# A change to a kernel

A Trainium2 kernel in raw Bass. Each change is traced through the code before it is run; then its result is given, and at the end why.

## The inputs

The reference program's inputs, by name, type and shape:

~~~text
x: float32 [6250, 256]
src: int32 [100000]
dst: int32 [100000]
L0_gnn_W: float32 [4, 64, 256]
L0_gnn_att: float32 [4, 128]
L0_mix_Wqkv: float32 [256, 768]
L0_mix_Wout: float32 [256, 256]
L0_mix_gamma: float32 [256]
L0_ffn_W_gat: float32 [256, 16]
L0_ffn_att_src: float32 [4, 4]
L0_ffn_att_dst: float32 [4, 4]
L0_ffn_b_gat: float32 [16]
L0_ffn_ln_gamma: float32 [16]
L0_ffn_ln_beta: float32 [16]
L0_ffn_W1: float32 [4, 256, 512]
L0_ffn_b1: float32 [4, 512]
L0_ffn_W2: float32 [4, 512, 256]
L0_ffn_b2: float32 [4, 256]
L0_ffn_edge_index: int32 [2, 131072]
~~~

## The kernel

This version passes the check below. Parts that the changes do not touch are left out, as marked.

~~~python
from contextlib import ExitStack
import concourse.bass as bass
from concourse import mybir
P = 128
N = 6250
NT = (N + P - 1) // P
NPAD = NT * P
LAST = N - (NT - 1) * P
D = 256
H = 4
EPS = 1e-5
NEG = -1.0e30
NOWHERE = 1 << 20
HIS = 64
MIX_HEADS, MIX_DIM = 8, 32
EXPERTS, HIDDEN = 4, 512
FFN_BLOCK = 7
F32 = mybir.dt.float32
BF16 = mybir.dt.bfloat16
FP16 = mybir.dt.float16
I32 = mybir.dt.int32
ALU = mybir.AluOpType
ACT = mybir.ActivationFunctionType
AX = mybir.AxisListType.X
class Graph:
    def __init__(self, name, edges, width, chunk, cols, slope):
        self.name, self.edges, self.width, self.chunk, self.cols, self.slope = name, edges, width, chunk, cols, slope
        self.per_head = cols // H
        self.chunks = width // chunk
        self.row = cols + H
        self.state = cols + 2 * H
        assert width % chunk == 0 and self.chunks % 2 == 0 and P * width >= edges
GNN = Graph("gnn", 100000, 784, 14, 256, 0.01)
FFN = Graph("ffn", 131072, 1024, 16, 16, 0.2)
SORT_BLOCKS = P
SORT_TILES = FFN.width // P
PUT_TILES = 2
def first(i):
    return isinstance(i, int) and i == 0
def in_pairs(eng, count, step):
    for s in range(2):
        step(s, 0, s)
    with eng.Fori(1, count // 2) as i:
        for s in range(2):
# ... lines 45 to 50 stand in the diff
    return ap.unsqueeze(2).to_broadcast([P, H, per_head])
class Kernel:
    def __init__(self, nc, io):
        self.nc, self.io = nc, io
        self.keep = ExitStack()
        self.scratch, self.sems = {}, {}
        self.part = "all"
    def sb(self, stack, name, shape, dt=F32):
        return stack.enter_context(self.nc.sbuf_tensor(f"{self.part}_{name}", list(shape), dt))
    def several(self, stack, name, *shapes):
        sizes = [1] * len(shapes)
        for n, shape in enumerate(shapes):
            for d in shape[1:]:
                sizes[n] *= d
        whole, at, views = self.sb(stack, name, [P, sum(sizes)]), 0, []
        for shape, size in zip(shapes, sizes):
            view = whole[0:shape[0], at:at + size]
            if len(shape) == 3:
                view = view.rearrange("p (a b) -> p a b", b=shape[2])
            elif len(shape) == 4:
                view = view.rearrange("p (a b c) -> p a b c", b=shape[2], c=shape[3])
            views.append(view)
            at += size
        return views
    def ps(self, stack, name, shape, dt=F32):
        return stack.enter_context(self.nc.psum_tensor(f"{self.part}_{name}", list(shape), dt))
    def sem(self, stack, name):
        sem = self.nc.alloc_semaphore(f"{self.part}_{name}")
        if stack not in self.sems:
            self.sems[stack] = []
            stack.callback(self.clear_sems, stack)
        self.sems[stack].append(sem)
        return sem
    def clear_sems(self, stack):
        self.nc.clear_and_free_semaphores(self.sems.pop(stack))
        self.nc.all_engine_barrier()
    def dram(self, name, shape, dt=F32):
        t = self.nc.dram_tensor(name, list(shape), dt, kind="Internal").ap()
        self.scratch[name] = t
        return t
    def setup(self):
        nc, io, keep = self.nc, self.io, self.keep
        self.ident = self.sb(keep, "ident", [P, P])
        self.ones = self.sb(keep, "ones", [P, P])
        self.below = self.sb(keep, "below", [P, P])
        self.ed = {g.name: self.sb(keep, f"ed_{g.name}", [P, NT, H]) for g in (GNN, FFN)}
        self.seg_at = {g.name: self.sb(keep, f"seg_at_{g.name}", [P, NT + 1], I32) for g in (GNN, FFN)}
        self.end_at = {g.name: self.sb(keep, f"end_at_{g.name}", [P, NT + 7], I32) for g in (GNN, FFN)}
        self.carry_at = {g.name: self.sb(keep, f"carry_at_{g.name}", [P, NT + 7], I32) for g in (GNN, FFN)}
        self.base_ffn = self.sb(keep, "base_ffn", [P, HIS])
        self.edge_src = {g.name: self.sb(keep, f"src_{g.name}", [P, g.width + 2 * g.chunk], I32)
                         for g in (GNN, FFN)}
        self.row_dram = {"gnn": self.dram("gnn_rows", [NPAD, GNN.row]), "ffn": self.dram("ffn_rows", [NPAD, FFN.row])}
        self.qkv_dram = self.dram("qkv", [NPAD, 3 * D])
        self.seg_dram = {g.name: self.dram(f"seg_{g.name}", [P * g.width, 1 + H]) for g in (GNN, FFN)}
        self.state_dram = {g.name: self.dram(f"state_{g.name}", [P * g.width, g.state]) for g in (GNN, FFN)}
        self.carry_dram = {g.name: self.dram(f"carry_{g.name}", [P, g.state]) for g in (GNN, FFN)}
        self.lo_dram = self.dram("dst_lo", [P, FFN.width], I32)
# ... lines 109 to 144 left out
    def segments(self, g, dst):
# ... lines 146 to 149 left out
        with ExitStack() as here:
# ... lines 151 to 202 left out
            def _(pe):
                def step(n, i, s):
                    pe.wait_ge(hot, n + 1)
                    for u in range(U):
                        mm = pe.matmul(hist[:, :], oh_lo[:, s, u, :], oh_hi[:, s, u, :],
                                       start=(first(n) and u == 0), stop=False, skip_group_check=True)
                    mm.then_inc(counted, 1)
                in_pairs(pe, groups, step)
# ... lines 211 to 214 left out
            def _(dve):
# ... lines 216 to 227 left out
                def step(n, i, s):
                    if not first(i):
                        dve.wait_ge(counted, n - 1)
                    for out, part, size in ((oh_lo, lo, P), (oh_hi, hi, HIS)):
                        ins = dve.tensor_tensor(out[:, s, :, :], iota[:, 0:size].unsqueeze(1).to_broadcast([P, U, size]),
                                                part[:, bass.ds(n * U, U)].unsqueeze(2).to_broadcast([P, U, size]),
                                                ALU.is_equal)
                    ins.then_inc(hot, 1)
                in_pairs(dve, groups, step)
# ... lines 237 to 288 left out
    def norm_stats(self, stack):
# ... lines 290 to 292 left out
        with ExitStack() as here:
# ... lines 294 to 303 left out
            def _(dve):
                dve.memset(eps[:, :], EPS)
                with dve.Fori(0, NT // 7) as i:
                    for u in range(7):
                        dve.bn_stats(st[:, u, :], self.X[:, bass.ds(i * 7 + u, 1), :].rearrange("p a d -> p (a d)"))
# ... lines 309 to 312 left out
                    dve.tensor_copy(mv[:, bass.ds(i * 7, 7), :], mv7[:, :, :])
# ... lines 314 to 322 left out
    def project(self):
# ... lines 324 to 326 left out
        with ExitStack() as here:
            mean, rstd = self.norm_stats(here)
            w_rows = self.sb(here, "w_rows", [P, 2, D])
            att = self.sb(here, "att", [P, 2, 2 * H])
            wz = self.sb(here, "wz", [P, 2, D + 2 * H])
            wqkv = self.sb(here, "wqkv", [P, 2, 3 * D])
            (xn, xt) = self.several(
                here, "turned_rows",
                [P, 2, D],
                [P, 2, 2, P])
            (z_row, qkv, km) = self.several(
                here, "kmax_parts",
                [P, 2, D + 2 * H],
                [P, 2, 3 * D],
                [P, D])
            kcol = self.sb(here, "kcol", [P, 2])
            kdiag = self.sb(here, "kdiag", [P, 2, P])
            tp = self.ps(here, "tp", [P, 2, 512])
            pz, pqk = self.ps(here, "pz", [P, 2, 512]), self.ps(here, "pqk", [P, 2, 512])
            pv = self.ps(here, "pv", [P, 2, 512])
            names = ("att_clear", "w_loaded", "w_turned", "w_ready", "xn_ready", "turned", "xt_ready", "projected",
                     "z_evac", "qk_evac", "km_ready", "k_turned", "k_diag", "k_spread")
            (att_clear, w_loaded, w_turned, w_ready, xn_ready, turned, xt_ready, projected,
             z_evac, qk_evac, km_ready, k_turned, k_diag, k_spread) = (self.sem(here, n) for n in names)
            z_out = [self.sem(here, f"z_out{s}") for s in range(2)]
            qkv_out = [self.sem(here, f"qkv_out{s}") for s in range(2)]
            block = here.enter_context(nc.Block())
            @block.sync
            def _(sp):
                sp.dma_start(w_rows[:, :, :], io["L0_gnn_W"].rearrange("h o i -> (h o) i").rearrange("(k p) i -> p k i", p=P)) \
                  .then_inc(w_loaded, 16)
                sp.dma_start(wqkv[:, :, :], io["L0_mix_Wqkv"].rearrange("(k p) c -> p k c", p=P)).then_inc(w_loaded, 16)
                sp.wait_ge(att_clear, 1)
                for h in range(H):
                    rows = slice(64 * (h % 2), 64 * (h % 2) + 64)
                    for side in range(2):
                        sp.dma_start(att[rows, h // 2, side * H + h:side * H + h + 1],
                                     io["L0_gnn_att"][h, 64 * side:64 * side + 64].rearrange("(o a) -> o a", a=1)) \
                          .then_inc(w_loaded, 16)
                sp.wait_ge(w_loaded, 160)
                def store(t, i, s):
                    sp.wait_ge(z_evac, t + 1)
                    sp.dma_start(self.row_dram["gnn"][bass.ds(t * P, P), :], z_row[:, s, 0:GNN.row]).then_inc(z_out[s], 16)
                    sp.wait_ge(qk_evac, t + 1)
                    sp.dma_start(self.qkv_dram[bass.ds(t * P, P), :], qkv[:, s, :]).then_inc(qkv_out[s], 16)
                in_pairs(sp, NT, store)
                for s in range(2):
                    sp.wait_ge(z_out[s], 16 * ((NT + 1 - s) // 2))
                    sp.wait_ge(qkv_out[s], 16 * ((NT + 1 - s) // 2))
            @block.tensor
            def _(pe):
                pe.wait_ge(w_loaded, 160)
                for k in range(2):
                    for r in range(2):
                        pe.transpose(pz[:, k, r * P:(r + 1) * P], w_rows[:, r, k * P:(k + 1) * P], ident[:, :])
                for k in range(2):
                    for r in range(2):
                        mm = pe.matmul(pqk[:, k, 0:2 * H], w_rows[:, r, k * P:(k + 1) * P], att[:, r, :],
# ... lines 385 to 397 stand in the diff
                        pe.wait_ge(qk_evac, t - 1)
                    for k in range(2):
                        pe.matmul(pz[:, s, 0:D + 2 * H], xt[:, s, k, :], wz[:, k, :], start=(k == 0), stop=(k == 1))
                    for k in range(2):
                        pe.matmul(pqk[:, s, :], xt[:, s, k, :], wqkv[:, k, 0:2 * D], start=(k == 0), stop=(k == 1))
# ... lines 403 to 409 stand in the diff
                mm.then_inc(k_turned, 1)
                pe.wait_ge(k_diag, 1)
                pe.wait_ge(z_evac, NT)
                for k in range(2):
                    mm = pe.matmul(pz[:, 0, k * P:(k + 1) * P], ones[:, :], kdiag[:, k, :], start=True, stop=True)
                mm.then_inc(k_spread, 1)
            @block.scalar
            def _(act):
                act.wait_ge(w_turned, 1)
                for k in range(2):
# ... lines 420 to 430 stand in the diff
                        act.wait_ge(qkv_out[s], i * 16)
                    act.activation(z_row[:, s, :], pz[:, s, 0:D + 2 * H], ACT.Copy)
# ... lines 433 to 449 stand in the diff
                        dve.wait_ge(qkv_out[s], i * 16)
# ... lines 451 to 457 stand in the diff
                dve.tensor_reduce(kcol[:, :], tp[:, :, 0:P], AX, ALU.max)
                dve.drain()
                for k in range(2):
                    ins = dve.tensor_scalar(kdiag[:, k, :], ident[:, :], kcol[:, k:k + 1], None, ALU.mult)
                ins.then_inc(k_diag, 1)
                dve.wait_ge(k_spread, 1)
                dve.tensor_copy(kmax[:, :], pz[:, 0, 0:D])
    def mix(self, room):
        nc, io = self.nc, self.io
        ident, ones, kmax = self.ident, self.ones, self.kmax
        SCALE = MIX_DIM ** -0.5
        G = 7
        groups = NT // G
        assert groups * G == NT
        out = room.rearrange("p k n -> p (k n)").rearrange("p (t d) -> p t d", d=D)
        with ExitStack() as here:
            (loaded, made, wout, gamma, bmask, ctx, rden, cw, qt, mx, sm, st, mv, mv7, std, eps) = self.several(
                here, "mix_parts",
                [P, 2, G * 2 * D],
                [P, 2, G * D],
                [P, 2, D],
                [P, D],
                [P, P],
                [P, 2, P],
                [P, 2],
                [P, 2, D],
                [P, 2, D],
                [P, 2, G * MIX_HEADS],
                [P, 2, G * MIX_HEADS],
                [P, G, 6],
                [P, NT, 2],
                [P, G, 2],
                [P, NT],
                [P, 1])
            pc = [self.ps(here, f"pc{j}", [P, 512]) for j in range(2)]
            pd = [self.ps(here, f"pd{j}", [P, 512]) for j in range(2)]
            pt, pm = self.ps(here, "pt", [P, 2, 512]), self.ps(here, "pm", [P, 2, 512])
            names = ("w_loaded", "shifted", "k_exp", "summed", "ctx_ready", "cw_made", "cw_ready", "q_shifted", "q_exp",
                     "q_ready", "q_turned", "qt_ready", "mixed", "mix_evac", "var_ready", "std_ready")
            (w_loaded, shifted, k_exp, summed, ctx_ready, cw_made, cw_ready, q_shifted, q_exp,
             q_ready, q_turned, qt_ready, mixed, mix_evac, var_ready, std_ready) = (self.sem(here, n) for n in names)
            kv_in = [self.sem(here, f"kv_in{s}") for s in range(2)]
            q_in = [self.sem(here, f"q_in{s}") for s in range(2)]
            block = here.enter_context(nc.Block())
            def kv(s):
                return loaded[:, s, :].rearrange("p (t d) -> p t d", d=2 * D)
            def tiles(tensor, s):
                return tensor[:, s, :].rearrange("p (t d) -> p t d", d=D)
            def q(s):
                return loaded[:, s, 0:G * D]
            def rows_of(g):
                return bass.ds(g * (G * P), G * P)
            def row(tensor, t):
                return tensor[:, bass.ds(t, 1), :].rearrange("p a d -> p (a d)")
            @block.sync
            def _(sp):
                sp.dma_start(wout[:, :, :], io["L0_mix_Wout"].rearrange("(k p) c -> p k c", p=P)).then_inc(w_loaded, 16)
                sp.dma_start(gamma[:, :], io["L0_mix_gamma"].partition_broadcast(P)).then_inc(w_loaded, 16)
                def load_kv(g, i, s):
                    if not first(i):
# ... lines 518 to 520 left out
                in_pairs(sp, groups, load_kv)
                def load_q(g, i, s):
                    if first(i):
# ... lines 524 to 528 left out
                in_pairs(sp, groups, load_q)
            @block.tensor
            def _(pe):
                def context(g, i, s):
                    pe.wait_ge(k_exp, g + 1)
                    for u in range(G):
                        head = first(g) and u == 0
# ... lines 536 to 544 left out
                in_pairs(pe, groups, context)
# ... lines 546 to 551 left out
                def rows_out(g, i, s):
                    def turn(u):
                        for j in range(2):
                            mm = pe.transpose(pt[:, (s + u) % 2, j * P:(j + 1) * P], tiles(made, s)[:, u, j * P:(j + 1) * P],
                                              ident[:, :])
                        mm.then_inc(q_turned, 1)
                    pe.wait_ge(q_ready, g + 1)
                    turn(0)
                    for u in range(G):
                        t, slot = g * G + u, (s + u) % 2
                        if u < G - 1:
                            turn(u + 1)
                        pe.wait_ge(qt_ready, t + 1)
                        if not (first(g) and u < 2):
# ... lines 566 to 570 left out
                in_pairs(pe, groups, rows_out)
            @block.scalar
            def _(act):
# ... lines 574 to 576 left out
                in_pairs(act, groups, exp_k)
                def copies(g, s):
                    for u in range(G):
                        t, slot = g * G + u, (s + u) % 2
                        act.wait_ge(q_turned, t + 1)
                        if not (first(g) and u < 2):
                            act.wait_ge(mixed, t - 1)
                        act.activation(qt[:, slot, :], pt[:, slot, 0:D], ACT.Copy).then_inc(qt_ready, 1)
                        act.wait_ge(mixed, t + 1)
                        act.activation(row(out, t), pm[:, slot, 0:D], ACT.Copy).then_inc(mix_evac, 1)
                def step(g, i, s):
                    act.wait_ge(q_shifted, g + 1)
                    act.activation(made[:, s, :], made[:, s, :], ACT.Exp).then_inc(q_exp, 1)
                    if not first(g):
                        copies(g - 1, 1 - s)
                in_pairs(act, groups, step)
# ... lines 593 to 596 left out
            def _(dve):
# ... lines 598 to 603 left out
                def shift_k(g, i, s):
                    dve.wait_ge(kv_in[s], i * 16 + 16)
                    if not first(i):
# ... lines 607 to 609 left out
                in_pairs(dve, groups, shift_k)
# ... lines 611 to 624 left out
                def shift_q(g, i, s):
# ... lines 626 to 628 left out
                    if not first(i):
# ... lines 630 to 640 left out
                def stats(g):
# ... lines 642 to 648 left out
                    dve.tensor_copy(mv[:, bass.ds(g * G, G), :], mv7[:, :, :])
                    dve.drain()
                def step(g, i, s):
                    shift_q(g, i, s)
                    if not first(g):
                        normalise_q(g - 1, 1 - s)
                    if not first(i):
                        stats(g - 2)
                in_pairs(dve, groups, step)
# ... lines 658 to 665 left out
                with dve.Fori(0, groups) as g:
                    for u in range(G):
                        t = g * G + u
                        dve.tensor_scalar(row(out, t), row(out, t), mv[:, bass.ds(t, 1), 0], std[:, bass.ds(t, 1)],
                                          ALU.subtract, ALU.mult)
                    dve.drain()
                    block7 = out[:, bass.ds(g * G, G), :]
                    dve.tensor_tensor(block7, block7, gamma[:, :].unsqueeze(1).to_broadcast([P, G, D]), ALU.mult)
                    dve.drain()
                    x7 = self.X[:, bass.ds(g * G, G), :]
                    dve.tensor_tensor(x7, x7, block7, ALU.add)
    def sort_columns(self, stack):
# ... lines 678 to 685 left out
        with ExitStack() as here:
            raw, rawf = self.sb(here, "raw", [P, W], I32), self.sb(here, "rawf", [P, W])
            di, hif = self.sb(here, "di", [P, W], I32), self.sb(here, "hif", [P, W])
            tp = self.ps(here, "tp", [P, 2, 512])
# ... lines 690 to 698 left out
            def _(pe):
                for n in range(2):
                    pe.wait_ge(raw_ready, n + 1)
                    for j in range(T):
                        mm = pe.transpose(tp[:, j // 4, (j % 4) * P:(j % 4 + 1) * P], rawf[:, j * P:(j + 1) * P], ident[:, :])
                    mm.then_inc(raw_turned, 1)
            @block.vector
            def _(dve):
                turned = tp[:, :, :].rearrange(flat)
# ... lines 708 to 732 left out
    def sort_parts(self, stack):
# ... lines 734 to 738 left out
        iota_w, iota_b, iota_p, earlier = self.iota_w, self.iota_b, self.iota_p, self.earlier
# ... lines 740 to 752 left out
        S, Q = T - PUT_TILES, PUT_TILES
# ... lines 754 to 766 left out
        class Steps:
            def sp_load(sp, b, i, s):
                if not first(i):
                    sp.wait_ge(hot, b - 1)
                sp.dma_start(row_d[:, s, :], dst[bass.ds(b * W, W)].partition_broadcast(P)).then_inc(rows_in[s], 16)
                sp.dma_start(row_lo[:, s, :], self.lo_dram[bass.ds(b, 1), :].rearrange("a w -> (a w)")
                             .partition_broadcast(P)).then_inc(rows_in[s], 16)
            def dve_prepare(dve, b, i, s):
                dve.drain()
                dve.wait_ge(rows_in[s], i * 32 + 32)
                if not first(i):
                    dve.wait_ge(looked_up, b * T - T)
                dve.tensor_scalar(oht[:, s, :], row_lo[:, s, :], iota_p[:, 0:1], None, ALU.is_equal)
                for out, part, size in ((oh_lo, lo, P), (oh_hi, hi, HIS)):
                    dve.tensor_tensor(out[:, s, :, :], iota_b[:, 0:size].unsqueeze(1).to_broadcast([P, T, size]),
                                      part[:, :, bass.ds(b, 1)].to_broadcast([P, T, size]), ALU.is_equal)
                for j in range(T):
                    ins = dve.scalar_tensor_tensor(equal[:, j, :], row_d[:, s, j * P:(j + 1) * P], dcol[:, j, bass.ds(b, 1)],
# ... lines 785 to 797 left out
            def act_tables(act, b):
                for j in range(T):
                    act.wait_ge(table_next, b * T + (j + 1))
                    act.activation(free_sb[:, j % 2, :], free[:, 0:HIS], ACT.Copy).then_inc(table_ready, 1)
            def dve_positions(dve, b, s, turn):
# ... lines 803 to 808 left out
                if not first(turn):
                    dve.wait_ge(scattered[s], turn * (16 * S))
                dve.tensor_tensor(away_at[:, s, :], slot[:, s, Q:T], intra[:, s, Q:T], ALU.add)
                dve.tensor_tensor(away_src[:, s, :], src_lo[:, Q:T, bass.ds(b, 1)].rearrange("p t b -> p (t b)"),
                                  src_hi[:, Q:T, bass.ds(b, 1)].rearrange("p t b -> p (t b)"), ALU.add) \
# ... lines 814 to 821 left out
                if not first(turn):
                    dve.wait_ge(put_done[s], turn)
# ... lines 824 to 827 left out
            def act_sources(act, b, s):
                for n in range(Q):
                    act.wait_ge(hot_w, b * Q + (n + 1))
                    act.activation(put_hi[:, s * Q + n, :], oh_p[:, s * Q + n, :], ACT.Copy, scale=src_hi[:, n, bass.ds(b, 1)])
                    act.activation(put_lo[:, s * Q + n, :], oh_p[:, s * Q + n, :], ACT.Copy, scale=src_lo[:, n, bass.ds(b, 1)]) \
# ... lines 833 to 945 left out
    def chunk_parts(self, g, stack, fin, finm):
        W, T, C, R, S, K = g.width, g.chunk, g.cols, g.row, g.state, g.per_head
# ... lines 948 to 965 left out
        class Steps:
# ... lines 967 to 981 left out
            def dve_logits(dve, c, i, s):
                at = bass.ds(c * T, T)
# ... lines 984 to 986 left out
                if not first(i):
# ... lines 988 to 1009 left out
            def dve_weigh(dve, c, s):
# ... lines 1011 to 1017 left out
                dve.tensor_copy(idx[:, s, :], src[:, bass.ds((c + 2) * T, T)]).then_inc(idx_ready, 1)
# ... lines 1019 to 1024 left out
            def act_rows(act, c, i, s):
                act.wait_ge(scanned, c + 1)
                if not first(i):
                    act.wait_ge(stored[s], i * 16)
                act.activation(rows[:, s, :, 0:C + H].rearrange("p t c -> p c t"), y[:, s, :, 1:T + 1], ACT.Copy)
                act.activation(rows[:, s, :, C + H:S].rearrange("p t h -> p h t"), m[:, s, :, 1:T + 1], ACT.Copy) \
                   .then_inc(rows_ready, 1)
            def sp_store(sp, c, s):
                sp.wait_ge(rows_ready, c + 1)
                sp.dma_start(by_part[:, bass.ds(c * T, T), :], rows[:, s, :, :]).then_inc(stored[s], 16)
# ... lines 1035 to 1043 left out
        C, S, K = g.cols, g.state, g.per_head
# ... lines 1045 to 1144 left out
        both = GNN.chunks // 2 - 1
# ... lines 1146 to 1277 left out
    def ffn_and_experts(self, fin, finm, xt_all):
# ... lines 1279 to 1286 left out
        with ExitStack() as here:
# ... lines 1288 to 1301 left out
            def walk(eng, step, rest):
                for e in range(EXPERTS):
                    step(0, e, e)
                with eng.Fori(1, blocks) as b:
                    for e in range(EXPERTS):
                        step(b, e, b * EXPERTS + e)
                if rest is not None:
                    with eng.Fori(blocks * EXPERTS, pairs) as i:
                        rest(i)
            @block.gpsimd
            def _(pool):
                bound = pool.to_reg(NPAD - 1)
                in_pairs(pool, FFN.chunks, lambda c, i, s: edge.pool_gather(pool, bound, c, s))
            @block.sync
            def _(sp):
# ... lines 1317 to 1323 left out
                def step(b, e, q):
                    edge.sp_store(sp, q * 2, 0)
                    edge.sp_store(sp, q * 2 + 1, 1)
                    sp.wait_ge(out_used, q * B + B)
                    sp.dma_start(by_tile[:, bass.ds(b * B, B), e, :], yrow[:, e % 2, :, :]).then_inc(y_out[e % 2], 16)
# ... lines 1329 to 1331 left out
                walk(sp, step, rest)
# ... lines 1333 to 1336 left out
            def _(pe):
                pe.wait_ge(w_loaded, 16 * EXPERTS * (3 + FT))
                def step(b, e, q):
                    for f in range(FT):
                        for half in range(2):
                            n = f * 2 + half
                            if not (begun(q, e) and n < 4):
                                pe.wait_ge(hid_ready, q * EH + (n - 3))
                            for k in range(2):
                                mm = pe.matmul(ph[:, n % 4, 0:HALF], w1[:, e, k, f * P:(f + 1) * P],
                                               xt_all[:, k, bass.ds(b * (B * P) + half * HALF, HALF)],
                                               start=(k == 0), stop=(k == 1))
                            mm.then_inc(hid_made, 1)
                    pe.wait_ge(hid_ready, q * EH + EH)
                    for t in range(B):
                        slot = (e * B + t) % 4
                        if not (begun(q, e) and t < 4):
                            pe.wait_ge(out_used, q * B + (t - 3))
                        pe.matmul(po[:, slot, 0:D], self.ones[0:1, :], b2[:, e, :], start=True, stop=False)
                        for f in range(FT):
                            mm = pe.matmul(po[:, slot, 0:D], hid[:, f, t * P:(t + 1) * P], w2[:, e, f, :],
                                           start=False, stop=(f == FT - 1))
                        mm.then_inc(out_made, 1)
                walk(pe, step, None)
            @block.scalar
            def _(act):
# ... lines 1363 to 1366 left out
                def step(b, e, q):
                    chunk(q * 2, q, 0)
                    if not begun(q, e):
                        act.wait_ge(out_made, q * B)
                    for f in range(FT):
                        for half in range(2):
                            n = f * 2 + half
                            act.wait_ge(hid_made, q * EH + (n + 1))
                            act.activation(hid[:, f, half * HALF:(half + 1) * HALF], ph[:, n % 4, 0:HALF],
                                           ACT.Gelu, bias=b1[:, e, f:f + 1]).then_inc(hid_ready, 1)
                    chunk(q * 2 + 1, q, 1)
# ... lines 1378 to 1380 left out
                walk(act, step, rest)
            @block.vector
            def _(dve):
# ... lines 1384 to 1388 left out
                def step(b, e, q):
                    chunk(q * 2, q, 0)
                    chunk(q * 2 + 1, q, 1)
                    if not (isinstance(q, int) and q < 2):
                        dve.wait_ge(y_out[e % 2], (b * (EXPERTS // 2) + e // 2) * 16)
                    for t in range(B):
                        dve.wait_ge(out_made, q * B + (t + 1))
                        dve.tensor_copy(yrow[:, e % 2, t, :], po[:, (e * B + t) % 4, 0:D]).then_inc(out_used, 1)
# ... lines 1397 to 1399 left out
                walk(dve, step, rest)
# ... lines 1401 to 1445 left out
    def gather_nodes(self, g, own=None, agg=None):
        nc = self.nc
        C, S, K = g.cols, g.state, g.per_head
# ... lines 1449 to 1452 left out
        with ExitStack() as here:
# ... lines 1454 to 1468 left out
            def _(pool):
# ... lines 1470 to 1478 left out
                in_pairs(pool, groups, gather)
            @block.scalar
            def _(act):
                def step(q, i, s):
                    act.wait_ge(shift_ready, q + 1)
                    flat = d[:, s, 0:parts, :, :].rearrange("p a g h -> p (a g h)")
                    act.activation(flat, flat, ACT.Exp).then_inc(exp_ready, 1)
                in_pairs(act, groups, step)
            @block.vector
            def _(dve):
                def prefill(q, s):
                    dve.memset(st[:, s, :, :, 0:C + H], 0.0)
                    dve.memset(st[:, s, :, :, C + H:S], NEG)
                    dve.tensor_copy(idx[:, s, 0, :], self.end_at[g.name][:, bass.ds(q * G, G)])
                    dve.tensor_copy(idx[:, s, 1, :], self.carry_at[g.name][:, bass.ds(q * G, G)]).then_inc(ready, 1)
# ... lines 1494 to 1499 left out
                def step(q, i, s):
                    at = bass.ds(q * G, G)
                    dve.drain()
                    dve.wait_ge(got[s], (i + 1) * (32 * G))
                    m0, m1 = st[:, s, :, 0, C + H:S], st[:, s, :, 1, C + H:S]
                    dve.tensor_tensor(mstar[:, :, :], m0, m1, ALU.max)
                    dve.drain()
                    if own is not None:
                        own_m = own[1][:, at, :]
                        dve.tensor_tensor(mstar[:, :, :], mstar[:, :, :], own_m, ALU.max)
                        dve.drain()
                        dve.tensor_tensor(d[:, s, 2, :, :], own_m, mstar[:, :, :], ALU.subtract)
                    dve.tensor_tensor(d[:, s, 0, :, :], m0, mstar[:, :, :], ALU.subtract)
                    dve.tensor_tensor(d[:, s, 1, :, :], m1, mstar[:, :, :], ALU.subtract)
                    dve.drain()
                    dve.sem_inc(shift_ready, 1)
                    dve.wait_ge(exp_ready, q + 1)
                    dve.tensor_tensor(by_head(ya[:, :, :]), by_head(st[:, s, :, 0, 0:C]), over_head(d[:, s, 0, :, :]), ALU.mult)
                    dve.tensor_tensor(by_head(yb[:, :, :]), by_head(st[:, s, :, 1, 0:C]), over_head(d[:, s, 1, :, :]), ALU.mult)
                    dve.tensor_tensor(den[:, :, :], st[:, s, :, 0, C:C + H], d[:, s, 0, :, :], ALU.mult)
                    dve.tensor_tensor(den2[:, :, :], st[:, s, :, 1, C:C + H], d[:, s, 1, :, :], ALU.mult)
                    dve.drain()
                    if not (isinstance(q, int) and q >= groups - 2):
                        prefill(q + 2, s)
                    dve.tensor_tensor(ya[:, :, :], ya[:, :, :], yb[:, :, :], ALU.add)
                    dve.tensor_tensor(den[:, :, :], den[:, :, :], den2[:, :, :], ALU.add)
                    dve.drain()
                    if own is not None:
                        dve.tensor_tensor(by_head(yb[:, :, :]), by_head(own[0][:, at, :]), over_head(d[:, s, 2, :, :]), ALU.mult)
                        dve.tensor_tensor(den[:, :, :], den[:, :, :], d[:, s, 2, :, :], ALU.add)
                        dve.drain()
                        dve.tensor_tensor(ya[:, :, :], ya[:, :, :], yb[:, :, :], ALU.add)
                        dve.tensor_scalar(den[:, :, :], den[:, :, :], 1e-16, None, ALU.add)
                    else:
                        dve.tensor_scalar(den[:, :, :], den[:, :, :], 1e-16, None, ALU.max)
                    dve.drain()
                    dve.reciprocal(den[:, :, :], den[:, :, :])
                    dve.drain()
                    if own is None:
                        dve.tensor_tensor(by_head(ya[:, :, :]), by_head(ya[:, :, :]), over_head(den[:, :, :]), ALU.mult)
                        dve.drain()
                        dve.tensor_tensor(self.X[:, at, :], self.X[:, at, :], ya[:, :, :], ALU.add)
                    else:
                        dve.tensor_tensor(by_head(agg[:, at, :]), by_head(ya[:, :, :]), over_head(den[:, :, :]), ALU.mult)
                in_pairs(dve, groups, step)
    def project_ffn(self, own_h, own_m, xt_all):
        nc, io = self.nc, self.io
        C = FFN.cols
        ident = self.ident
        with ExitStack() as here:
            mean, rstd = self.norm_stats(here)
            att = self.sb(here, "att", [C, 2 * H])
            w = self.sb(here, "w_ffn", [P, 2, C + 2 * H])
            wt = self.sb(here, "w_turned_sb", [C, 2, P])
            (xn, xt, rows, own) = self.several(
                here, "row_parts",
                [P, 2, D],
                [P, 2, 2, P],
                [P, 2, C + 2 * H],
                [P, NT, H])
            tp, pz, pw = self.ps(here, "tp", [P, 2, 512]), self.ps(here, "pz", [P, 2, 512]), self.ps(here, "pw", [P, 512])
            names = ("att_clear", "w_loaded", "w_turned", "wt_ready", "w_made", "w_ready", "xn_ready", "turned", "xt_ready",
                     "projected", "evac")
            (att_clear, w_loaded, w_turned, wt_ready, w_made, w_ready, xn_ready, turned, xt_ready, projected, evac) = \
                (self.sem(here, n) for n in names)
            stored = [self.sem(here, f"stored{s}") for s in range(2)]
            block = here.enter_context(nc.Block())
            @block.sync
            def _(sp):
                sp.dma_start(w[:, :, 0:C], io["L0_ffn_W_gat"].rearrange("(k p) c -> p k c", p=P)).then_inc(w_loaded, 16)
                sp.wait_ge(att_clear, 1)
                for side, name in enumerate(("L0_ffn_att_src", "L0_ffn_att_dst")):
                    for h in range(H):
                        sp.dma_start(att[h * EXPERTS:(h + 1) * EXPERTS, side * H + h:side * H + h + 1],
                                     io[name][h, :].rearrange("(e a) -> e a", a=1)).then_inc(w_loaded, 16)
                sp.wait_ge(w_loaded, 144)
                def store(t, i, s):
                    sp.wait_ge(evac, t + 1)
                    sp.dma_start(self.row_dram["ffn"][bass.ds(t * P, P), :], rows[:, s, 0:FFN.row]).then_inc(stored[s], 16)
                in_pairs(sp, NT, store)
                for s in range(2):
                    sp.wait_ge(stored[s], 16 * ((NT + 1 - s) // 2))
            @block.tensor
            def _(pe):
                pe.wait_ge(w_loaded, 144)
                for k in range(2):
                    mm = pe.transpose(tp[0:C, k, 0:P], w[:, k, 0:C], ident[:, :])
                mm.then_inc(w_turned, 1)
                pe.wait_ge(wt_ready, 1)
                for k in range(2):
# ... lines 1590 to 1609 stand in the diff
                for k in range(2):
                    ins = act.activation(wt[:, k, :], tp[0:C, k, 0:P], ACT.Copy)
                ins.then_inc(wt_ready, 1)
                act.wait_ge(w_made, 1)
# ... lines 1614 to 1625 stand in the diff
                    act.activation(rows[:, s, :], pz[:, s, 0:C + 2 * H], ACT.Copy)
                    flat = "p a h -> p (a h)"
                    act.activation(own_h[:, bass.ds(t, 1), :].rearrange(flat), pz[:, s, 0:C], ACT.Copy)
# ... lines 1629 to 1635 stand in the diff
                def step(t, i, s):
                    if not first(i):
                        dve.wait_ge(turned, t - 1)
                    dve.tensor_scalar(xn[:, s, :], self.X[:, bass.ds(t, 1), :].rearrange("p a d -> p (a d)"),
                                      mean[:, bass.ds(t, 1)], rstd[:, bass.ds(t, 1)], ALU.subtract, ALU.mult) \
                       .then_inc(xn_ready, 1)
                in_pairs(dve, NT, step)
                dve.wait_ge(evac, NT)
                dve.tensor_tensor(own[:, :, :], own[:, :, :], self.ed["ffn"][:, :, :], ALU.add)
                dve.drain()
                dve.scalar_tensor_tensor(own_m[:, :, :], own[:, :, :], FFN.slope, own[:, :, :], ALU.mult, ALU.max)
    def route(self, agg, gate):
        nc, io = self.nc, self.io
        C = FFN.cols
        with ExitStack() as here:
            (par, y, sq, mean, var, std, eps, sc, rank, cmp, tops, is_top, ex, ws) = self.several(
                here, "route_parts",
                [P, 3, C],
                [P, NT, C],
                [P, NT, C],
                [P, NT],
                [P, NT],
                [P, NT],
                [P, 1],
                [P, NT, EXPERTS],
                [P, NT, EXPERTS],
                [P, NT, EXPERTS],
                [P, 2, NT],
                [P, 2, NT, EXPERTS],
                [P, NT],
                [P, 2, NT])
            par_in, var_ready, std_ready, diff_ready, ex_ready = \
                (self.sem(here, n) for n in ("par_in", "var_ready", "std_ready", "diff_ready", "ex_ready"))
            block = here.enter_context(nc.Block())
            @block.sync
            def _(sp):
                for n, name in enumerate(("L0_ffn_b_gat", "L0_ffn_ln_gamma", "L0_ffn_ln_beta")):
                    sp.dma_start(par[:, n, :], io[name].partition_broadcast(P)).then_inc(par_in, 16)
            @block.scalar
            def _(act):
                act.wait_ge(var_ready, 1)
                act.activation(std[:, :], var[:, :], ACT.Sqrt, bias=eps[:, 0:1], scale=1.0 / C).then_inc(std_ready, 1)
                act.wait_ge(diff_ready, 1)
                act.activation(ex[:, :], ex[:, :], ACT.Exp).then_inc(ex_ready, 1)
            @block.vector
            def _(dve):
                def op(call, *args):
                    call(*args)
                    dve.drain()
                def over_nodes(ap):
                    return ap.unsqueeze(1).to_broadcast([P, NT, C])
                def over(ap, n):
                    return ap.unsqueeze(2).to_broadcast([P, NT, n])
                dve.memset(eps[:, :], EPS)
                dve.wait_ge(par_in, 48)
                op(dve.tensor_tensor, y[:, :, :], agg[:, 0:NT, :], over_nodes(par[:, 0, :]), ALU.add)
                op(dve.tensor_reduce, mean[:, :], y[:, :, :], AX, ALU.add)
# ... lines 1693 to 1732 left out
    def run(self, out):
        def begin(part):
            self.part = part
        with self.keep:
# ... lines 1737 to 1757 left out
            with ExitStack() as later:
# ... lines 1759 to 1765 left out
                xt_all = self.sb(later, "xt_all", [P, 2, NPAD])
                with ExitStack() as with_x:
# ... lines 1768 to 1770 left out
                    self.mix(xt_all)
# ... lines 1772 to 1774 left out
                    self.project_ffn(own_h, own_m, xt_all)
                    begin("x_stored")
                    self.store_x()
                with ExitStack() as mine:
# ... lines 1779 to 1782 left out
                    self.ffn_and_experts(fin, finm, xt_all)
# ... lines 1784 to 1809 left out
~~~

## The check

Each version is built for the chip and then run in the instruction-level simulator with its race detector on. The run must end, and the outputs must be finite and agree with the reference within bounds. A version can fail by a data race, a semaphore race, a deadlock, NaN or inf, wrong values, a read of memory that it has not written, or a refusal by the build. The simulator fills memory that was never written with NaN and refuses most reads of bytes that still belong to an earlier tile.

## Change 1, to the kernel above

~~~diff
--- before.py
+++ after.py
@@ -45,6 +45,13 @@
             step(i * 2 + s, i, s)
     if count % 2:
         step(count - 1, count // 2, 0)
+def in_two_stages(eng, count, front, back):
+    def step(t, i, s):
+        front(t, i, s)
+        if not first(t):
+            back(t - 1, i - 1 if s == 0 else i, 1 - s)
+    in_pairs(eng, count, step)
+    back(count - 1, (count - 1) // 2, (count - 1) % 2)
 def tile_rows(t):
     return LAST if isinstance(t, int) and t == NT - 1 else P
 def heads(ap, per_head):
@@ -385,13 +392,14 @@
                                        start=(r == 0), stop=(r == 1))
                 mm.then_inc(w_turned, 1)
                 pe.wait_ge(w_ready, 1)
-                def step(t, i, s):
+                def turn(t, i, s):
                     pe.wait_ge(xn_ready, t + 1)
                     if not first(i):
                         pe.wait_ge(xt_ready, t - 1)
                     for k in range(2):
                         mm = pe.transpose(tp[:, s, k * P:(k + 1) * P], xn[:, s, k * P:(k + 1) * P], ident[:, :])
                     mm.then_inc(turned, 1)
+                def products(t, i, s):
                     pe.wait_ge(xt_ready, t + 1)
                     if not first(i):
                         pe.wait_ge(z_evac, t - 1)
@@ -403,7 +411,7 @@
                     for k in range(2):
                         mm = pe.matmul(pv[:, s, 0:D], xt[:, s, k, :], wqkv[:, k, 2 * D:3 * D], start=(k == 0), stop=(k == 1))
                     mm.then_inc(projected, 1)
-                in_pairs(pe, NT, step)
+                in_two_stages(pe, NT, turn, products)
                 pe.wait_ge(km_ready, 1)
                 for k in range(2):
                     mm = pe.transpose(tp[:, k, 0:P], km[:, k * P:(k + 1) * P], ident[:, :])
@@ -420,11 +428,12 @@
                     act.activation(wz[:, k, 0:D], pz[:, k, 0:D], ACT.Copy)
                     ins = act.activation(wz[:, k, D:D + 2 * H], pqk[:, k, 0:2 * H], ACT.Copy)
                 ins.then_inc(w_ready, 1)
-                def step(t, i, s):
+                def copy_turned(t, i, s):
                     act.wait_ge(turned, t + 1)
                     if not first(i):
                         act.wait_ge(projected, t - 1)
                     act.activation(xt[:, s, :, :].rearrange("p k n -> p (k n)"), tp[:, s, 0:D], ACT.Copy).then_inc(xt_ready, 1)
+                def copy_products(t, i, s):
                     act.wait_ge(projected, t + 1)
                     if not first(i):
                         act.wait_ge(z_out[s], i * 16)
@@ -433,17 +442,18 @@
                     act.activation(self.ed["gnn"][:, bass.ds(t, 1), :].rearrange("p a h -> p (a h)"),
                                    pz[:, s, D + H:D + 2 * H], ACT.Copy)
                     act.activation(qkv[:, s, 2 * D:3 * D], pv[:, s, 0:D], ACT.Copy).then_inc(z_evac, 1)
-                in_pairs(act, NT, step)
+                in_two_stages(act, NT, copy_turned, copy_products)
             @block.vector
             def _(dve):
                 dve.memset(att[:, :, :], 0.0).then_inc(att_clear, 1)
                 dve.memset(km[:, :], NEG)
-                def step(t, i, s):
+                def normalise(t, i, s):
                     if not first(i):
                         dve.wait_ge(turned, t - 1)
                     dve.tensor_scalar(xn[:, s, :], self.X[:, bass.ds(t, 1), :].rearrange("p a d -> p (a d)"),
                                       mean[:, bass.ds(t, 1)], rstd[:, bass.ds(t, 1)], ALU.subtract, ALU.mult) \
                        .then_inc(xn_ready, 1)
+                def take_products(t, i, s):
                     dve.drain()
                     dve.wait_ge(projected, t + 1)
                     if not first(i):
@@ -451,7 +461,7 @@
                     rows = tile_rows(t)
                     dve.tensor_tensor(km[0:rows, :], km[0:rows, :], pqk[0:rows, s, D:2 * D], ALU.max)
                     dve.tensor_copy(qkv[:, s, 0:2 * D], pqk[:, s, :]).then_inc(qk_evac, 1)
-                in_pairs(dve, NT, step)
+                in_two_stages(dve, NT, normalise, take_products)
                 dve.drain()
                 dve.sem_inc(km_ready, 1)
                 dve.wait_ge(k_turned, 1)
@@ -1590,20 +1600,21 @@
                     mm = pe.matmul(pw[:, k * 2 * H:(k + 1) * 2 * H], wt[:, k, :], att[:, :], start=True, stop=True)
                 mm.then_inc(w_made, 1)
                 pe.wait_ge(w_ready, 1)
-                def step(t, i, s):
+                def turn(t, i, s):
                     pe.wait_ge(xn_ready, t + 1)
                     if not first(i):
                         pe.wait_ge(xt_ready, t - 1)
                     for k in range(2):
                         mm = pe.transpose(tp[:, s, k * P:(k + 1) * P], xn[:, s, k * P:(k + 1) * P], ident[:, :])
                     mm.then_inc(turned, 1)
+                def products(t, i, s):
                     pe.wait_ge(xt_ready, t + 1)
                     if not first(i):
                         pe.wait_ge(evac, t - 1)
                     for k in range(2):
                         mm = pe.matmul(pz[:, s, 0:C + 2 * H], xt[:, s, k, :], w[:, k, :], start=(k == 0), stop=(k == 1))
                     mm.then_inc(projected, 1)
-                in_pairs(pe, NT, step)
+                in_two_stages(pe, NT, turn, products)
             @block.scalar
             def _(act):
                 act.wait_ge(w_turned, 1)
@@ -1614,12 +1625,13 @@
                 for k in range(2):
                     ins = act.activation(w[:, k, C:C + 2 * H], pw[:, k * 2 * H:(k + 1) * 2 * H], ACT.Copy)
                 ins.then_inc(w_ready, 1)
-                def step(t, i, s):
+                def copy_turned(t, i, s):
                     act.wait_ge(turned, t + 1)
                     if not first(i):
                         act.wait_ge(projected, t - 1)
+                    act.activation(xt_all[:, :, bass.ds(t * P, P)], tp[:, s, 0:D].rearrange("p (k n) -> p k n", k=2), ACT.Copy)
                     act.activation(xt[:, s, :, :].rearrange("p k n -> p (k n)"), tp[:, s, 0:D], ACT.Copy).then_inc(xt_ready, 1)
-                    act.activation(xt_all[:, :, bass.ds(t * P, P)], tp[:, s, 0:D].rearrange("p (k n) -> p k n", k=2), ACT.Copy)
+                def copy_products(t, i, s):
                     act.wait_ge(projected, t + 1)
                     if not first(i):
                         act.wait_ge(stored[s], i * 16)
@@ -1629,7 +1641,7 @@
                     act.activation(own[:, bass.ds(t, 1), :].rearrange(flat), pz[:, s, C:C + H], ACT.Copy)
                     act.activation(self.ed["ffn"][:, bass.ds(t, 1), :].rearrange(flat), pz[:, s, C + H:C + 2 * H], ACT.Copy) \
                        .then_inc(evac, 1)
-                in_pairs(act, NT, step)
+                in_two_stages(act, NT, copy_turned, copy_products)
             @block.vector
             def _(dve):
                 dve.memset(att[:, :], 0.0).then_inc(att_clear, 1)
~~~

### Trace

1. The hunks in order.
 - New helper `in_two_stages`: calls `front(t)`, then `back(t-1)`, and one last `back`.
 - project PE: `step` split into `turn` (xn, `tp`, `turned`) and `products` (xt, `pz`, `pqk`, `pv`, `projected`).
 - project ACT: split into `copy_turned` (`tp`, xt, `xt_ready`) and `copy_products` (`z_row`, `ed`, `qkv`, `z_evac`).
 - project DVE: split into `normalise` (xn, `xn_ready`) and `take_products` (`km`, `qkv`, `qk_evac`).
 - project_ffn PE: the same split, with `evac`.
 - project_ffn ACT: the same split, and the `xt_all` copy moves ahead of the xt copy that carries `xt_ready`.

2. Helper indices. N = 6250 gives NT = 49 and LAST = 106. `in_pairs` calls step at (0,0,0) and (1,0,1), loops i = 1..23 with t = 2i+s, then calls (48,24,0).
 - t=0: front only, because `first(0)` holds. t=1: `back(0, 0, 0)`.
 - Loop i=1, s=0, t=2: `back(1, i-1, 1)`, whose index is 0 at run time. i=1, s=1, t=3: `back(2, i, 0)`, pair index 1.
 - Middle, i=10: `back(19, 9, 1)`, then `back(20, 10, 0)`.
 - Tail: `back(47, 23, 1)`, then `back(48, 24, 0)`, since (49-1)//2 = 24 and 48 % 2 = 0.
 Every tile gets back once, with pair index t//2 and slot t%2. Tile 48 arrives as a Python int, so `tile_rows(48)` still gives 106 rows, and no loop trip treats tile 48 as full.

3. Does back(1) inside the loop misbehave? Its i is an expression, so `first(i)` is False and the guarded waits are emitted. On trip i=1 they read `pe.wait_ge(z_evac, t - 1)` with t=1, value 0, the same 0 for `qk_evac`, and `act.wait_ge(z_out[s], i * 16)` with i=0, value 0. All are met at once. Slot 1 has no earlier tile, so no ordering is lost. On trip i=2 the same instruction handles tile 3 and waits for `z_evac` ≥ 2 and `z_out[1]` ≥ 16, which is tile 1. These are right.

4. Deadlock in project. Queue orders:
 PE: turn0, turn1, prod0, turn2, prod1, and so on. ACT: ct0, ct1, cp0, ct2, cp1. DVE: norm0, norm1, take0, norm2, take1.
 - turn(t) needs norm(t) and `xt_ready` ≥ t-1, which is ct(t-2).
 - ct(t) needs turn(t) and `projected` ≥ t-1, which is prod(t-2). PE issues prod(t-2) right before turn(t).
 - prod(t-1) needs ct(t-1), cp(t-3) and take(t-3).
 - norm(t) follows take(t-2) on DVE. That needs prod(t-2), which follows turn(t-1), which needs norm(t-1), already done.
 - cp(t-1) follows ct(t) and needs prod(t-1). prod(t-1) needs ct(t-1), not ct(t).
 - turn(t) precedes prod(t-1) and needs norm(t), which DVE issues before take(t-1).
 - cp(t) also waits for the slot's store of t-2. SP issues that store after cp(t-2) and take(t-2), and waits on nothing newer.
 Every edge points to an earlier stage. At the tail, prod48 needs ct48, which ACT issues in its step 48 before cp47, and cp48 comes after. No cycle.

5. Is `tp[:, s]` overwritten while ACT still reads it? turn(t) for t ≥ 2 waits for `xt_ready` ≥ t-1, so the copies of tiles 0..t-2 are done. Tile t-1 lies in the other slot. A slot of 512 fp32 is 2048 bytes, one bank, so turn(2) in bank 0 beside ct1 in bank 1 raises no collision; the Trainium skill's PSUM page guards by bank and quadrant. Closed by `pe.wait_ge(xt_ready, t - 1)`.

6. `pz`, `pv`, `pqk`. prod(t) waits for `z_evac` ≥ t-1. That increment sits on ACT's last copy, from `pv`, after the `z_row` and `ed` copies; the ScalarE queue is strict FIFO by the PSUM page. `qk_evac` sits on DVE's second read of `pqk`, after the max. The two engines read different tensors. 264, 512 and 256 columns each fit a bank. Before tile 0 these banks held weight products, and `pe.wait_ge(w_ready, 1)` covers their reads.

7. xt and xn. ct(t) rewrites `xt[:, s]` after `projected` ≥ t-1, so prod(t-2), the last reader of that slot, is done; the increment is on its final matmul, and matmuls complete in program order. norm(t) rewrites `xn[:, s]` after `turned` ≥ t-1, which is turn(t-2). Two slots suffice because front runs one tile ahead.

8. 8. Does `km` keep its ordering on DVE after the split? `take_products` begins with `dve.drain()`, so the previous max, and for tile 0 the memset to NEG, has landed first. The page on VectorE warns that the automatic DRAIN after each op does not make a same-engine read after a write safe, and the explicit drain went along with the max. After the helper, `dve.drain()` and `dve.sem_inc(km_ready, 1)` follow take48, so PE's turn of `km` sees the final data. PE then reuses `tp`; both slots were read, because prod48 waited for `xt_ready` ≥ 49. Reuse of `pz` keeps `pe.wait_ge(z_evac, NT)`. The `kcol` reduction waits for `k_turned`.

9. Stores. store(t) waits for `z_evac` and `qk_evac` ≥ t+1. cp(t) and take(t) wait for `z_out[s]` or `qkv_out[s]` ≥ 16·(t//2), all earlier stores of the slot. At most one DMA per slot semaphore is in flight, as the DMA page demands: store(t+2) needs the copies that waited for store(t). The final totals, 16·25 and 16·24, match 25 even and 24 odd tiles. No semaphore has gained a second kind of incrementer.

10. project_ffn. With turn(t+2) now able to run before cp(t), is the `xt_all` copy's read of `tp` still covered? The old order left it after `xt_ready`, which would have exposed it to turn(t+2). The diff puts `xt_all` first, and the xt copy that follows carries `.then_inc(xt_ready, 1)`. FIFO on ScalarE puts both reads before the increment. `xt_all` spans t·128..t·128+127, at most column 6271 of NPAD = 6272.

11. Rest of project_ffn. prod(t) waits for `evac` ≥ t-1; `evac` is on the last of the copies from `pz[:, s]`. DVE is untouched: norm(t) needs only turn(t-2), so the order of step 4 holds without a take stage. `rows` is guarded by `stored[s]` ≥ 16·i with the correct pair index. Afterwards `dve.wait_ge(evac, NT)` reaches 49 through the final `back`, so `own` and `ed` are complete. The earlier use of `tp` by the weight turn ends before `wt_ready`.

12. Names and legality. `mm` is assigned in `turn` and again in `products` before each `then_inc`; `rows` and `flat` stay in the function that uses them. No operand, shape or allocation is new; the `xt_all` instruction only moves. Slices at `t-1` are register expressions with minimum 1 in the loop, so none goes below zero.

13. Weighing. No fault was found in order, count or index. The riskiest access is the `tp` slot in project_ffn, read twice by ACT while PE runs a tile ahead; it is closed by moving the `xt_all` copy before the xt copy with `.then_inc(xt_ready, 1)`. The remaining doubt is the register-valued wait of 0 for tile 1, which is trivially met. The forecast is that the version passes.

Verdict before the run: it passes the check (chance of passing: 93 in 100).

### Result

The version passed the check.

## Why change 1 passed

A near version failed with a data race:

~~~text
PsumBankConflict: PSUM bank conflict (core 0): PE WRITE(project_ffn_tp) and the earlier Activation READ(project_ffn_tp) both use PSUM bank 0, partitions 0-31, and nothing orders them: the earlier instruction is Activation instruction #2314 and engine PE is only synchronized with Activation instructions through #2313.
Prior Instruction I-5851 : ACT Activation out=[dt.float32@ffn_xt_all_set:[[12544, 128], [6272, 2], [1, 128]]] in=[dt.float32@project_ffn_tp_set:[[1024, 128], [1, 256]], 0, 1, 0] func=ActivationFunctionType.Copy 
[cut]
~~~

From that version to this one:

~~~diff
--- before.py
+++ after.py
@@ -1630,6 +1630,6 @@
                     if not first(i):
                         act.wait_ge(projected, t - 1)
+                    act.activation(xt_all[:, :, bass.ds(t * P, P)], tp[:, s, 0:D].rearrange("p (k n) -> p k n", k=2), ACT.Copy)
                     act.activation(xt[:, s, :, :].rearrange("p k n -> p (k n)"), tp[:, s, 0:D], ACT.Copy).then_inc(xt_ready, 1)
-                    act.activation(xt_all[:, :, bass.ds(t * P, P)], tp[:, s, 0:D].rearrange("p (k n) -> p k n", k=2), ACT.Copy)
                 def copy_products(t, i, s):
                     act.wait_ge(projected, t + 1)
~~~

The easiest place to break is the two ACT reads of `tp[:, s]` in `project_ffn`. `turn` overwrites that slot two tiles later, guarded only by `pe.wait_ge(xt_ready, t - 1)`.

In the kernel before the change, the `xt_all` copy stood after the copy carrying `.then_inc(xt_ready, 1)` and was still safe. PE finished tile t+1's `pe.wait_ge(xt_ready, t + 1)`, which for that tile waits for t+2, before turning tile t+2. That wait needs ACT's increment for tile t+1, which follows the `xt_all` copy of tile t on ACT's queue.

With `in_two_stages`, PE runs `turn(t+2)` straight after `products(t)`. It has then waited only for `xt_ready` ≥ t+1, the increment of tile t itself. Every read of the slot must therefore come before that increment. Placing the `xt_all` copy first does this, since the Trainium skill's PSUM page calls the ScalarE queue strict FIFO.

The near version differs only in that order. Its message names the `xt_all` activation as the prior read, #2314, with PE synchronised through #2313. The pair is PE's write and ACT's read of `project_ffn_tp` in bank 0. The rule comes from the code's semaphore counts and from the PSUM page's ban on two engines in one bank and quadrant.

On a chip. No chip run of this version is shown, and a pass in the simulator leaves that open.

The trace in hindsight. The forecast was right. Step 10 decided it: it asked whether `turn(t+2)` could meet the `xt_all` read of `tp` and closed this by the moved copy, which the near run confirms. Recounted: 25 even and 24 odd tiles, `back(47, 23, 1)` then `back(48, 24, 0)`, column 6271 of 6272, and 264 columns for `pz` in `project`. Step 10 did not say why the old order had been safe before the split, namely the next tile's `xt_ready` wait on PE. The pass settles, in the simulator, step 13's doubt about the zero-valued waits for tile 1.

To carry over. When a loop is split so that one engine runs a stage ahead, recheck each buffer that has two readers: if its reuse is guarded only by one increment, that increment must follow the last reader, because a later wait that used to cover it may now come after the overwrite.
